# A change to a kernel

A Trainium2 kernel in raw Bass. Each change is traced through the code before it is run; then its result is given, and at the end why.

## The inputs

From the reference program:

~~~python
kernel_name = 'mk_xattn_ffn_d1_seqx_r4_3c2c3c'
~~~

The reference program's inputs, by name, type and shape:

~~~text
x: float32 [16, 256, 256]
ctx_1024: float32 [16, 256, 256]
L0_xattn_ifgate_w: float32 [16, 768]
L0_xattn_ifgate_b: float32 [16]
L0_xattn_outnorm_w: float32 [256]
L0_ffn_w1_w: float32 [1024, 256]
L0_ffn_w1_s: float32 [1024]
L0_ffn_w2_w: float32 [1024, 256]
L0_ffn_w2_s: float32 [1024]
L0_ffn_h1_w: float32 [1024, 1024]
L0_ffn_h1_s: float32 [1024]
L0_ffn_h2_w: float32 [1024, 1024]
L0_ffn_h2_s: float32 [1024]
L0_ffn_w3_w: float32 [256, 1024]
L0_ffn_w3_s: float32 [256]
~~~

## The kernel

This version passes the check below. Parts that the changes do not touch are left out, as marked.

~~~python
from contextlib import ExitStack
import numpy as np
import concourse.bass as bass
from concourse import mybir
ALU = mybir.AluOpType
ACT = mybir.ActivationFunctionType
AX = mybir.AxisListType
F32 = mybir.dt.float32
F32R = mybir.dt.float32r
BF16 = mybir.dt.bfloat16
I32 = mybir.dt.int32
P = 128
BATCH, SEQ, DIM = 16, 256, 256
# ... lines 14 to 16 left out
CH = DIM // P
# ... lines 18 to 29 left out
NT = W * SEQ
# ... lines 31 to 61 left out
def build(nc, x, ctx_tok, ctx_t, gate_w, gate_b, outnorm_w, w_cols, scales, w3_s, out):
    with ExitStack() as stack:
        def sb(name, shape, dt=F32):
            return stack.enter_context(nc.sbuf_tensor(name, shape, dt))
        def sem(name):
            return stack.enter_context(nc.semaphore(name))
# ... lines 68 to 72 left out
        z2_hi, z2_lo = h_hi[1][:, 0:CH], h_lo[1][:, 0:CH]
# ... lines 74 to 118 left out
        ps_f = stack.enter_context(nc.psum_tensor("ps_f", [P, 4, NT], F32))
# ... lines 120 to 250 left out
        def x1_first(q):
            return ps_f[:, q, 0:DIM]
        def x_landed(j):
            return s_xin[j % 2], 16 * (j // 2 + j % 2)
        def spread_out(h):
            return ps_f[:, h // 2, h % 2 * SEQ:(h % 2 + 1) * SEQ]
        def score_out(j, b, rowgrp):
            return ps_f[:, rowgrp] if first(j) and b else ps_a[:, rowgrp]
        def value_out(j, b, t):
            if first(j):
                return (ps_f if b else ps_a)[:, 2 + t, 0:HEADS * DV]
# ... lines 262 to 294 left out
        def _(sp):
# ... lines 296 to 313 left out
            def spread_max(j):
# ... lines 315 to 320 left out
                for b in range(W):
                    part = slice(b * HEADS, (b + 1) * HEADS)
# ... lines 323 to 409 left out
        def _(pool):
            pool.memset(gb_in[:], 0.0).then_inc(s_gb0, 1)
            def load_weights(loads):
                for n in loads:
                    layer, units = LOADS[n]
                    start = sum(u for _, u in LOADS[:n]) * UNIT
                    part = slice(start, start + units * UNIT)
# ... lines 417 to 424 left out
            def split_gate_weights():
# ... lines 426 to 430 left out
                for k, r0 in enumerate((ROW_G, ROW_FLOOR)):
                    at = slice(HEADS + r0, 2 * HEADS + r0)
                    pool.tensor_copy(gw_split[:, :, at], gw[:, :, k * HEADS:(k + 1) * HEADS]).then_inc(s_gw_split, 1)
                pool.wait_ge(s_gw_split, 2)
                for k, r0 in enumerate((ROW_G, ROW_FLOOR)):
                    at = slice(HEADS + r0, 2 * HEADS + r0)
                    low = slice(ROW_LOW + HEADS + r0, ROW_LOW + 2 * HEADS + r0)
# ... lines 438 to 502 left out
        def _(act):
# ... lines 504 to 564 left out
            def masked_decays(bank):
                act.wait_ge(s_spread, HEADS // 2 + bank + 1)
                for h in (2 * bank, 2 * bank + 1):
# ... lines 568 to 571 left out
                if bank % 2:
# ... lines 573 to 575 left out
                near = value_out(0, b, 0)
                act.activation(num[:].rearrange("p (b t e) -> p b t e", b=W, t=TILES)[:, b, 0], near, ACT.Copy).then_inc(done, 1)
                squares = h_sq.rearrange("p (b t h d) -> p b t h d", b=W, t=TILES, h=HEADS)[:, b, 0]
                act.activation(squares, near.rearrange("p (h e) -> p h e", e=DV)[:, :, 0:DH], ACT.Square).then_inc(s_square, 1)
            def first_num_square():
                act.wait_ge(s_num, 1)
                squares = h_sq.rearrange("p (b t h d) -> p b t h d", b=W, t=TILES, h=HEADS)[:, :, 1]
                both = heads.rearrange("p (b t h) e -> p b t h e", b=W, t=TILES)[:, :, 1, :, 0:DH]
                act.activation(squares, both, ACT.Square).then_inc(s_square, 1)
            def take_near(j):
                dst = num[:].rearrange("p (b t e) -> p b t e", b=W, t=TILES)[:, :, 0]
                act.wait_ge(s_pv, Q * j + W)
                act.activation(dst, ps_a[:, 2:4, 0:HEADS * DV], ACT.Copy).then_inc(s_near, 1)
            def root(n, logs, v, y):
                act.wait_ge(s_var, n + 1)
                act.activation(logs, v, ACT.Ln).then_inc(s_log, 1)
                act.wait_ge(s_log, n + 1)
                act.activation(y, logs, ACT.Exp, scale=-0.5).then_inc(s_root, 1)
            def keep_keys_part():
                act.wait_ge(s_keys_part, 1)
                act.activation(keys_part, gate_of(1)[0:GATE_COLS], ACT.Copy).then_inc(s_keys_kept, 1)
            def centre_first():
                act.wait_ge(s_mean, 1)
                for q in CENTRED:
                    act.activation(z2[:, q], x1_first(q), ACT.Identity, bias=minus_mean[:, q:q + 1]).then_inc(s_centred, 1)
            def scale_first():
                act.wait_ge(s_norm_root, 1)
                for n, q in enumerate(CENTRED):
                    act.wait_ge(s_centred, n + 1)
                    act.activation(z2[:, q], z2[:, q], ACT.Copy, scale=nw[:, 3, q:q + 1]).then_inc(s_z2_scaled, 1)
            def take_z2T(j):
                if first(j):
                    act.wait_ge(s_z2T_first, 1)
                    act.activation(z2_hi[:, 0], ps_a[:, 0], ACT.Copy).then_inc(s_z2hi_first, 1)
                    act.wait_ge(s_z2T, 1)
                    act.activation(z2_hi[:, 1], ps_a[:, 1], ACT.Copy).then_inc(s_z2hi, 1)
                    return
                act.wait_ge(s_z2T, j + 1)
                act.activation(z2_hi, ps_a[:, 0:CH], ACT.Copy).then_inc(s_z2hi, 1)
            def silu(i, m):
                bank = (turn_of(i) + 2 * m) % 4
                act.wait_ge(s_a, KH * i + m + 1)
                act.activation(work[:, m % 2], ps_f[:, bank], ACT.Silu, scale=scl[:, 0, m:m + 1]).then_inc(s_silu, 1)
            def hi_1(i, m):
                act.wait_ge(s_hf, KH * i + m + 1)
                act.activation(h_hi[0][:, m], work[:, 2 + m % 2], ACT.Copy).then_inc(s_hi1, 1)
            def gelu(i, layer, m):
                n = 2 * KH * i + KH * layer + m
                act.wait_ge(s_mm, n + 1)
                if layer == 0 and m < GELU:
                    act.wait_ge(s_lo1, KH * i + KH)
                else:
                    act.wait_ge(s_lo, n - GELU + 1)
                act.activation(work[:, m % GELU], ps_f[:, (turn_of(i) + m) % 4], ACT.Gelu,
                               scale=scl[:, 2 + layer, m:m + 1]).then_inc(s_gelu, 1)
                act.wait_ge(s_gelu, n + 1)
                if layer == 1 and m == 4 and isinstance(i, int) and i + 2 < PAIRS:
                    act.wait_ge(s_gate, i + 3)
                act.activation(h_hi[1 - layer][:, m], work[:, m % GELU], ACT.Copy).then_inc(s_hi, 1)
            def batch(i, a_stage, g_stage):
                j, g = i + 1, i + 2
                for m in range(KH):
                    silu(i, m)
                    if m >= 1:
                        hi_1(i, m - 1)
                    if first(i) and m == 3:
                        take_cols(1)
                hi_1(i, KH - 1)
                if a_stage:
                    decay_cols(j)
                    for b in range(W):
                        decays(j, b)
                for m in range(KH):
                    gelu(i, 0, m)
                    if a_stage and m == 5:
                        take_near(j)
                if g_stage:
                    split_keys(g)
                    take_zT(g)
                for m in range(KH):
                    gelu(i, 1, m)
                    if g_stage and m == 2:
                        take_gate_low(g)
                    if g_stage and m == 3:
                        soft_cap(g)
                        softplus(g)
                    if g_stage and m == 7:
                        take_cols(g)
                if a_stage:
                    take_z2T(j)
            act.dma_start(xs[0][:, TILES:Q], x[0][:, TILES:Q]).then_inc(s_x_first[1], 16)
            act.dma_start(ctxT(0), ctx_t[0]).then_inc(s_ctxT[0], 16)
            act.preload_act_table_set("natural_log_exp_and_others")
            root(0, nw[:, 1, 0:Q], nw[:, 0, 0:Q], nw[:, 3, 0:Q])
            act.preload_act_table_set("exp_and_others")
            take_zT(0)
            act.wait_ge(s_gb, 1)
            soft_cap(0)
            act.wait_ge(s_cleared, 2)
            softplus(0)
            keep_keys_part()
            take_cols(0)
            decay_cols(0)
            first_decays(0)
            masked_decays(0)
            first_decays(1)
            for bank in range(1, HEADS // 2):
                masked_decays(bank)
            act.wait_ge(s_gw_split, 4)
            first_near(0, s_near_first)
            first_near(1, s_near)
            first_num_square()
            take_zT(1)
            root(1, rms[:, 1, 0:Q * HEADS], rms[:, 0, 0:Q * HEADS], rms[:, 3, 0:Q * HEADS])
            act.preload_act_table_set("exp_and_others")
            soft_cap(1)
            softplus(1)
            root(2, nw[:, 1, 0:Q], nw[:, 0, 0:Q], nw[:, 3, 0:Q])
            centre_first()
            scale_first()
            take_z2T(0)
            act.preload_act_table_set("silu_and_others")
            act.wait_ge(s_scl, 16)
            for i in range(PAIRS):
                batch(i, i + 1 < PAIRS, i + 2 < PAIRS)
            def general_path(i):
                take_z2T(PAIRS + i)
                batch(PAIRS + i, False, False)
            if_general(act, general_path)
        @block.vector
        def _(dve):
            count = {}
            def link(chain, base, ins):
                count[chain] = count.get(chain, 0) + 1
                ins.then_inc(chain, 1)
                dve.wait_ge(chain, base + count[chain])
            def rsqrt(chain, base, tile, n):
                v, half, prod, y = (tile[:, k, 0:n] for k in range(4))
                link(chain, base, dve.tensor_scalar(half.bitcast(I32), v.bitcast(I32), 1, None, ALU.logical_shift_right))
                link(chain, base, dve.tensor_scalar(y.bitcast(I32), half.bitcast(I32), -1.0, float(RSQRT_SEED), ALU.mult, ALU.add))
                for _ in range(3):
                    link(chain, base, dve.tensor_tensor(prod, y, y, ALU.mult))
                    link(chain, base, dve.scalar_tensor_tensor(prod, prod, -0.5, v, ALU.mult, ALU.mult))
                    link(chain, base, dve.scalar_tensor_tensor(y, prod, 1.5, y, ALU.add, ALU.mult))
            def newton(tile, n, done=None):
                v, half, prod, y = (tile[:, k, 0:n] for k in range(4))
                link(s_lead, 0, dve.tensor_tensor(prod, y, y, ALU.mult))
                link(s_lead, 0, dve.scalar_tensor_tensor(prod, prod, -0.5, v, ALU.mult, ALU.mult))
                refined = dve.scalar_tensor_tensor(y, prod, 1.5, y, ALU.add, ALU.mult)
                if done is None:
                    link(s_lead, 0, refined)
                else:
                    refined.then_inc(done, 1)
                    dve.wait_ge(done, 1)
            def first_norm_stats(src):
                for q in range(Q):
                    dve.wait_ge(s_x_first[q // TILES], 16)
                    last = dve.bn_stats(stats[:, q], src[:, q])
                link(s_lead, 0, last)
                for q in range(Q):
                    last = dve.bn_aggr(mv[:, q], stats[:, q])
                link(s_lead, 0, last)
                dve.tensor_scalar(nw[:, 0, 0:Q], mv[:, :, 1], LN_EPS, None, ALU.add).then_inc(s_var, 1)
            def first_norm_apply(root, src, dst, done):
                dve.wait_ge(s_root, root + 1)
                newton(nw, Q)
                for q in range(Q):
# ... lines 743 to 778 left out
            def add_gate_low(j):
                dve.wait_ge(s_gate_low, j - W + 1)
                dve.tensor_tensor(gate_sum, gate_out[0:GATE_COLS], gate_low, ALU.add).then_inc(s_gate_sum, 1)
            def scan_f(j):
                dve.wait_ge(s_gact, GATE_STEPS * j + GATE_STEPS)
                n = SCAN_STEPS * j
                f = f_row
                dve.tensor_tensor_scan(f, f, f, 0.0, ALU.add, ALU.max).then_inc(s_scan, 1)
            def shift_g(j):
                n = SCAN_STEPS * j
                f = f_row
                dve.wait_ge(s_scan, n + 1)
                g = rows[ROW_G:ROW_G + BH]
                dve.scalar_tensor_tensor(g, g, CAP, f, ALU.mult, ALU.add).then_inc(s_scan, 1)
                dve.wait_ge(s_scan, n + 2)
# ... lines 794 to 877 left out
            def first_residual():
                dve.wait_ge(s_zT, 2)
                for q in range(Q):
                    at = slice(q * HEADS, (q + 1) * HEADS)
# ... lines 882 to 885 left out
            def keep_first_x1(half):
                dve.wait_ge(s_mixed, Q)
                dve.wait_ge(s_x1, Q)
                at = slice(half * TILES, (half + 1) * TILES)
                dve.tensor_tensor(xs[0][:, at], z[:, at], xs[0][:, at], ALU.add).then_inc(s_resid, 1 + half)
# ... lines 891 to 960 left out
            def take_z2T(j):
                if first(j):
                    dve.wait_ge(s_z2hi_first, 1)
                    dve.tensor_tensor(z2_lo[:, 0], ps_a[:, 0], z2_hi[:, 0].bitcast(F32), ALU.subtract).then_inc(s_z2lo_first, 1)
                    dve.wait_ge(s_z2hi, 1)
                    dve.tensor_tensor(z2_lo[:, 1], ps_a[:, 1], z2_hi[:, 1].bitcast(F32), ALU.subtract).then_inc(s_z2lo, 1)
                    return
                dve.wait_ge(s_z2hi, j + 1)
                dve.tensor_tensor(z2_lo, ps_a[:, 0:CH], z2_hi.bitcast(F32), ALU.subtract).then_inc(s_z2lo, 1)
            def swiglu(i, m):
                n = KH * i + m
                bank = (turn_of(i) + 2 * m + 1) % 4
# ... lines 973 to 976 left out
                dve.scalar_tensor_tensor(work[:, 2 + m % 2], ps_f[:, bank], scl[:, 1, m:m + 1], work[:, m % 2],
# ... lines 978 to 983 left out
                dve.tensor_tensor(h_lo[1 - layer][:, m], work[:, m % GELU], h_hi[1 - layer][:, m].bitcast(F32),
                                  ALU.subtract).then_inc(s_lo, 1)
            def finish(i):
                kept = resident(i)[:].rearrange("p (b t) d -> p b (t d)", b=W)
                scale = w3s_b[:].rearrange("p (o d) -> p o d", o=1).to_broadcast([P, TILES, DIM])
                if first(i):
                    dve.wait_ge(s_w3s, 16)
                for b in range(W):
                    dve.wait_ge(s_ymm, Q * i + W * TILES - W + b + 1)
                    bank = (turn_of(i) + b) % 4
                    dve.tensor_tensor(y_tmp[:, b].rearrange("p (t d) -> p t d", t=TILES),
                                      ps_f[:, bank].rearrange("p (t d) -> p t d", t=TILES), scale, ALU.mult).then_inc(s_ysc, 1)
                if isinstance(i, int):
                    dve.wait_ge(s_x1kept, 16 * i + 16)
                for b in range(W):
                    dve.wait_ge(s_ysc, W * i + b + 1)
                    dve.tensor_tensor(kept[:, b], y_tmp[:, b], kept[:, b], ALU.add).then_inc(s_y, 1)
            def decide():
                dve.wait_ge(s_inexact_all, 1)
                dve.tensor_scalar(general[:], ps_a[0:1, 0, 0:1], 0.0, None, ALU.is_gt).then_inc(s_general, 1)
            def finish_last(i):
                for q in range(Q):
                    b, t = q // TILES, q % TILES
                    at, bank = slice(t * DIM, (t + 1) * DIM), (turn_of(i) + q) % 4
                    dve.wait_ge(s_ymm, Q * i + q + 1)
                    if q == TILES:
                        decide()
                    scaled = dve.tensor_tensor(y_tmp[:, b, at], ps_f[:, bank, 0:DIM], w3s_b[:], ALU.mult)
                    if t:
                        scaled.then_inc(s_ysc, 1)
                        dve.wait_ge(s_ysc, W * i + b + 1)
                    else:
                        scaled.then_inc(s_tail_scaled, 1)
                        dve.wait_ge(s_tail_scaled, b + 1)
                        dve.wait_ge(s_x1kept, 16 * i + 16)
                    kept = resident(i)[:, q]
                    dve.tensor_tensor(kept, y_tmp[:, b, at], kept, ALU.add).then_inc(s_y if t else s_tail_y, 1)
            def compare(n):
                if n == 0:
                    for layer in range(LAYERS):
                        weights_in(dve, layer)
                dve.wait_ge(s_raw[n % RAW], 16 * (n // RAW) + 16)
                if n >= 2:
                    dve.wait_ge(s_inexact, n - 1)
                dve.scalar_tensor_tensor(marks(n), raw(n), 1.0, wgt[:, n * UNIT:(n + 1) * UNIT].bitcast(F32),
                                         ALU.mult, ALU.not_equal, accum_out=inexact[:, n:n + 1]).then_inc(s_inexact, 1)
            def sum_inexact():
                dve.wait_ge(s_inexact, UNITS)
                dve.tensor_reduce(inexact_sum[:], inexact[:], AX.X, ALU.add).then_inc(s_inexact_sum, 1)
            def batch(i, a_stage, g_stage, last=False):
                j, g = i + 1, i + 2
                for m in range(KH):
                    swiglu(i, m)
                    if first(i) and m < W:
                        keep_first_x1(m)
                    if m >= 1:
                        lo_1(i, m - 1)
                lo_1(i, KH - 1)
                if a_stage:
                    masks(j)
                    floors(j)
                    weigh_scores(j, 0)
                for m in range(KH):
                    lo(i, 0, m)
                    if a_stage and m == 1:
                        weigh_scores(j, 1)
                    if g_stage and m == 3:
                        norm_1_stats(g)
                    if g_stage and m == 4:
                        norm_rsqrt(s_norm1, g)
                        norm_1_apply(g)
                    if a_stage and m == 5:
                        take_state(j)
                    if a_stage and m == 6:
                        take_far(j)
                    if a_stage and m == 7:
                        take_num(j)
                        mix_divide(j)
                    if last:
                        compare(COMPARED_BEFORE_LAST + m)
                if a_stage:
                    mix_square(j)
                    mix_rsqrt(j)
                    residual(j)
                    norm_2_stats(j, xs[j % 2])
                for m in range(KH):
                    lo(i, 1, m)
                    if a_stage and m == 1:
                        norm_rsqrt(s_norm2, j)
                        norm_2_apply(j, xs[j % 2])
                    if g_stage and m == 2:
                        add_gate_low(g)
                    if g_stage and m == 3:
                        scan_f(g)
                        shift_g(g)
                    if g_stage and m == 4:
                        scan_m(g)
                    if last:
                        compare(COMPARED_BEFORE_LAST + KH + m)
                    elif a_stage and not g_stage and m >= KH - COMPARED_BEFORE_LAST:
                        compare(m - KH + COMPARED_BEFORE_LAST)
                if last:
                    sum_inexact()
                if a_stage:
                    take_z2T(j)
                if last:
                    finish_last(i)
                else:
                    finish(i)
            dve.memset(rows[:], 0.0).then_inc(s_cleared, 1)
            dve.memset(state[:, 0:2 * SEQ], 0.0).then_inc(s_cleared, 1)
            first_norm_stats(xs[0])
            first_norm_apply(0, xs[0], z, s_z_first)
            dve.wait_ge(s_const, 16)
            dve.tensor_scalar(gb[:], gb_in[:], 1.0 / CAP, None, ALU.mult).then_inc(s_gb, 1)
            norm_1_stats(1)
            norm_rsqrt(s_norm1, 1)
            norm_1_apply(1)
            scan_f(0)
            shift_g(0)
            scan_m(0)
            dve.wait_ge(s_ident, 8)
            first_masks()
            floors(0)
            weigh_scores(0, 0)
            take_state(0)
            weigh_scores(0, 1)
            take_far(0)
            first_num(0)
            first_num(1)
            first_divide()
            first_reduce(0)
            first_reduce(1)
            first_mix()
            first_residual()
            first_norm_2_stats()
            scan_f(1)
            first_norm_2_apply()
            shift_g(1)
            running_max(1)
            take_z2T(0)
            offsets(1)
            dve.wait_ge(s_scl, 16)
            for i in range(PAIRS):
                batch(i, i + 1 < PAIRS, i + 2 < PAIRS, last=i == PAIRS - 1)
            def general_path(i):
                g = PAIRS + i
                dve.wait_ge(s_x1in, 16 * i + 16)
                norm_2_stats(g, xs[0])
                norm_rsqrt(s_norm2, g)
                norm_2_apply(g, xs[0])
                take_z2T(g)
                batch(g, False, False)
            if_general(dve, general_path)
        @block.tensor
        def _(pe):
            def turn(src, to, done):
                for c in range(CH):
                    for q in range(Q):
                        last = pe.transpose(to[:, c, q * P:(q + 1) * P], src[:, q, c * P:(c + 1) * P], ident[:])
                last.then_inc(done, 1)
            def turn_z(j):
                pe.wait_ge(s_z, j)
                if j >= 2:
                    pe.wait_ge(s_num, j)
                else:
                    pe.wait_ge(s_far, j)
                turn(z, ps_a[:, 0:CH], s_zT)
            def turn_first(src, ready, half_done, done):
                for q in range(Q):
                    pe.wait_ge(ready, q + 1)
                    for c in range(CH):
                        last = pe.transpose(ps_a[:, c, q * P:(q + 1) * P], src[:, q, c * P:(c + 1) * P], ident[:])
                        if q == Q - 1:
                            last.then_inc(done if c else half_done, 1)
            def turn_z2(j):
                pe.wait_ge(s_z2, j)
                if isinstance(j, int) and 0 < j < PAIRS - 1:
                    pe.wait_ge(s_zhi, j)
                turn(z2, ps_a[:, 0:CH], s_z2T)
            def plain_gates(j, source, base):
                to = gate_of(j)[0:GATE_COLS]
                for c in range(CH):
                    if first(j) and base == 0:
                        pe.wait_ge(s_zTe if c else s_zTe_first, 1)
                    for b in range(W):
                        at = slice(HEADS * (1 - b), HEADS * (1 - b) + GATE_COLS)
# ... lines 1171 to 1173 left out
            def plain_gates_keys(j):
                pe.wait_ge(s_gw_plain, 3)
                pe.wait_ge(s_ctxT[j], 16)
                if j:
                    to = gate_of(1)[0:GATE_COLS]
                    for c in range(CH):
                        for b in range(W):
                            at = slice(HEADS * (1 - b), HEADS * (1 - b) + GATE_COLS)
# ... lines 1182 to 1223 left out
            def gates(j):
# ... lines 1225 to 1229 left out
                for b in range(W):
                    at = slice(HEADS * (1 - b), HEADS * (1 - b) + SPLIT_COLS)
# ... lines 1232 to 1236 left out
                for b in range(W):
                    at = slice(HEADS * (1 - b), HEADS * (1 - b) + SPLIT_COLS)
# ... lines 1239 to 1245 left out
                for t in range(TILES):
                    last = pe.transpose(rows_out[:, t * ROWS:(t + 1) * ROWS], rows[:, t * P:(t + 1) * P], ident[0:ROWS, 0:ROWS])
                last.then_inc(s_colT, 1)
            def scores(j, b):
                if b == 0:
                    pe.wait_ge(s_zTe, j + 1)
                    pe.wait_ge(s_cols, j + 1)
                    reuse(pe, s_z2lo, j)
                    reuse(pe, s_num, j)
                elif first(j):
                    pe.wait_ge(s_exp, EXP_STEPS)
                else:
                    pe.wait_ge(s_smat, SMAT_STEPS * j + ROWGRP)
                for t in range(TILES):
                    for c in range(CH):
                        for r in range(ROWGRP):
                            d = slice(r * DH, (r + 1) * DH)
                            col = (c * TILES + t) * P
                            at = slice((b * TILES + t) * P, (b * TILES + t + 1) * P)
                            last = pe.matmul(score_out(j, b, r)[:, col:col + P], ctxT(j)[d, c, at], zT(j)[d, c, at], start=True, stop=True)
                last.then_inc(s_qk, 1)
            def make_state(j):
                pe.wait_ge(s_kwt, j + 1)
                pe.wait_ge(s_smat, SMAT_STEPS * j + (ROWGRP if first(j) else SMAT_STEPS))
                for b in range(W):
                    for h in range(HEADS):
                        strip = slice(h % ROWGRP * DH, (h % ROWGRP + 1) * DH)
                        last = pe.matmul(ps_a[strip, b, h * DV:(h + 1) * DV], k_wt[:, b, h, :],
                                         v_aug[:, b * TILES, h, :], start=True, stop=True)
                last.then_inc(s_st, 1)
            def values_of_head(j, b, h, t):
                for n in range(STRIPS):
                    strip = slice(n * STRIP, (n + 1) * STRIP)
                    last = pe.matmul(value_out(j, b, t)[strip, h * DV:(h + 1) * DV], decay_of(b, h, t)[:, strip],
                                     v_aug[:, b * TILES + t, h, :], start=True, stop=True)
                return last
            def first_values(b, part):
                pe.wait_ge(s_smat, ROWGRP * b + 2 * part + 2)
                for r in FIRST_WEIGHED[2 * part:2 * part + 2]:
                    for h in (r, r + ROWGRP):
                        for t in range(TILES):
                            if (b, part) == (0, 1):
                                for n in range(W):
                                    strip = slice(n * P // W, (n + 1) * P // W)
                                    last = pe.matmul(value_out(0, b, t)[strip, h * DV:(h + 1) * DV], decay_of(b, h, t)[:, strip],
                                                     v_aug[:, b * TILES + t, h, :], start=True, stop=True)
                            else:
                                last = values_of_head(0, b, h, t)
                last.then_inc(s_pv, 1)
            def values(j, t, b):
                if t == 1:
                    pe.wait_ge(s_near, j + 1)
                for h in range(HEADS):
                    last = values_of_head(j, b, h, t)
                last.then_inc(s_pv, 1)
            def read_state(j):
                pe.wait_ge(s_state, j + 1)
                for b in range(W):
                    at = slice((b * TILES + 1) * P, (b * TILES + 2) * P)
                    for c in range(CH):
                        n = ROWGRP * DV
                        last = pe.matmul(ps_a[:, b, c * n:(c + 1) * n], zT(j)[:, c, at],
                                         state[:, (b * CH + c) * n:(b * CH + c + 1) * n], start=True, stop=True)
                last.then_inc(s_farmm, 1)
            def columns(u, col, width, as_is):
                if as_is:
                    slot = ORDER.index(u) % STAGE
                    return stage[:, slot * UNIT + col:slot * UNIT + col + width]
                return wgt[:, u * UNIT + col:u * UNIT + col + width]
            def moving(a, as_is):
                return a.bitcast(F32) if as_is else a
            def swiglu(i, m, as_is):
                bank = (turn_of(i) + 2 * m) % 4
                if m == 1:
                    reuse(pe, s_ysc, W * i)
                if m >= 2:
                    pe.wait_ge(s_hf, KH * i + m - 1)
                per = KH // N_W1
                for half, base in enumerate((UNIT_W1, UNIT_W2)):
                    if as_is and m % per == 0:
                        pe.wait_ge(*unit_landed(i - PAIRS, base + m // per))
                    for c in range(CH):
                        w = columns(base + m // per, (m % per * CH + c) * P, P, as_is)
                        pe.matmul(ps_f[:, bank + half], w, moving(z2_hi[:, c], as_is), start=(c == 0), stop=False)
                        last = pe.matmul(ps_f[:, bank + half], w, moving(z2_lo[:, c], as_is), start=False, stop=(c == CH - 1))
                    last.then_inc(s_ab if half else s_a, 1)
            def first_swiglu():
                for part, landed in ((z2_hi, (s_z2hi_first, s_z2hi)), (z2_lo, (s_z2lo_first, s_z2lo))):
                    for c in range(CH):
                        pe.wait_ge(landed[c], 1)
                        for half, base in enumerate((UNIT_W1, UNIT_W2)):
                            last = pe.matmul(ps_f[:, half], columns(base, c * P, P, False), part[:, c],
                                             start=(part is z2_hi and c == 0), stop=(part is z2_lo and c == CH - 1))
                            if part is z2_lo and c == CH - 1:
                                last.then_inc(s_ab if half else s_a, 1)
            def hidden(i, layer, m, ks, as_is):
                group = KH * layer + m
                unit = UNIT_H1 + group
                bank = (turn_of(i) + m) % 4
                if ks[0] == 0:
                    if as_is:
                        pe.wait_ge(*unit_landed(i - PAIRS, unit))
                    if group < 4:
                        pe.wait_ge(s_hf, KH * i + 7 + group // 2)
                    else:
                        pe.wait_ge(s_gelu, 2 * KH * i + group - 3)
                for k in ks:
                    if m < 2:
                        if layer == 0:
                            pe.wait_ge(s_lo1, KH * i + k + 1)
                        else:
                            pe.wait_ge(s_lo, 2 * KH * i + k + 1)
                    w = columns(unit, k * P, P, as_is)
                    pe.matmul(ps_f[:, bank], w, moving(h_hi[layer][:, k], as_is), start=(k == 0), stop=False)
                    last = pe.matmul(ps_f[:, bank], w, moving(h_lo[layer][:, k], as_is), start=False, stop=(k == KH - 1))
                if ks[-1] == KH - 1:
                    last.then_inc(s_mm, 1)
            def hidden_layer(i, layer, as_is, between, within, after):
                for k in range(KH - 1):
                    for m in range(2):
                        hidden(i, layer, m, (k,), as_is)
                    between(k)
                for m in range(2):
                    hidden(i, layer, m, range(KH - 1, KH), as_is)
                    after(m)
                for m in range(2, KH):
                    hidden(i, layer, m, range(KH // 2), as_is)
                    within(m)
                    hidden(i, layer, m, range(KH // 2, KH), as_is)
                    after(m)
            def count_inexact():
                pe.wait_ge(s_inexact_sum, 1)
                pe.matmul(ps_a[0:1, 0, 0:1], inexact_sum[:], ones[:], start=True, stop=True).then_inc(s_inexact_all, 1)
            def project(i, as_is, final):
                per = UNIT // DIM
                def part(b, t, ks):
                    q = b * TILES + t
                    n = q if final else b
                    bank, col = (turn_of(i) + n) % 4, 0 if final else t * DIM
                    for k in ks:
                        if as_is and k % per == 0:
                            pe.wait_ge(*unit_landed(i - PAIRS, UNIT_W3 + k // per))
                        pe.wait_ge(s_lo, 2 * KH * i + KH + max(k + 1, 5 + n))
                        w = columns(UNIT_W3 + k // per, k % per * DIM, DIM, as_is)
                        to = ps_f[:, bank, col:col + DIM]
                        pe.matmul(to, moving(h_hi[0][:, k, q * P:(q + 1) * P], as_is), w, start=(k == 0), stop=False)
                        last = pe.matmul(to, moving(h_lo[0][:, k, q * P:(q + 1) * P], as_is), w, start=False, stop=(k == KH - 1))
                    return last
                if final:
                    for t in range(TILES):
                        part(0, t, range(KH - 1))
                    for t in range(TILES):
                        part(0, t, range(KH - 1, KH)).then_inc(s_ymm, 1)
                    count_inexact()
                    for t in range(TILES):
                        part(1, t, range(KH)).then_inc(s_ymm, 1)
                    return
                for b in range(W):
                    part(b, 0, range(KH - 1))
                for b in range(W):
                    part(b, 0, range(KH - 1, KH)).then_inc(s_ymm, 1)
                for b in range(W):
                    part(b, 1, range(KH)).then_inc(s_ymm, 1)
            def batch(i, a_stage, g_stage, as_is=False, last=False):
                j, g = i + 1, i + 2
                if as_is:
                    pe.wait_ge(s_y, W * i)
                weights_in(pe, 0)
# ... lines 1414 to 1417 left out
                for m in range(1 if first(i) else 0, KH):
                    swiglu(i, m, as_is)
# ... lines 1420 to 1430 left out
                def after_3(m):
                    if g_stage and m == 2:
# ... lines 1433 to 1435 left out
                    if g_stage and m == 7:
# ... lines 1437 to 1444 left out
                def between_3(k):
                    if g_stage and k == 3:
# ... lines 1447 to 1450 left out
                hidden_layer(i, 0, as_is, between_2, within_2, after_2)
                weights_in(pe, 2)
                hidden_layer(i, 1, as_is, between_3, within_3, after_3)
                weights_in(pe, 3)
                project(i, as_is, last)
            def keep_clock(products, bank):
                for _ in range(products):
                    pe.matmul(bank[:, 0:P], ident[:], ident[:], start=True, stop=True)
            def keep_clock_wide(products, bank):
                moving_in = ident[:].rearrange("p (o n) -> p o n", o=1).to_broadcast([P, NT // P, P])
                for _ in range(products):
                    pe.matmul(bank.rearrange("p (o n) -> p o n", o=NT // P), ident[:], moving_in, start=True, stop=True)
            pe.wait_ge(s_ident, 5)
            keep_clock_wide(2, ps_f[:, 3])
            keep_clock(2, ps_f[:, 3])
            plain_gates_keys(0)
            turn_first(z, s_z_first, s_zT_first, s_zT)
            keep_clock(2, ps_f[:, 3])
            plain_gates_normed(0)
            plain_gates_keys(1)
            keep_clock_wide(2, ps_f[:, 3])
            keep_clock(2, ps_f[:, 3])
# ... lines 1473 to 1479 left out
            for bank in range(HEADS // 2):
                pe.wait_ge(s_mask, bank + 1)
                spread_maxima(1, 2 * bank)
                if bank == 1:
# ... lines 1484 to 1503 left out
            def general_path(i):
                turn_z2(PAIRS + i)
                batch(PAIRS + i, False, False, as_is=True)
# ... lines 1507 to 1545 left out
~~~

## The check

Each version is built for the chip and then run in the instruction-level simulator with its race detector on. The run must end, and the outputs must be finite and agree with the reference within bounds. A version can fail by a data race, a semaphore race, a deadlock, NaN or inf, wrong values, a read of memory that it has not written, or a refusal by the build. The simulator fills memory that was never written with NaN and refuses most reads of bytes that still belong to an earlier tile. The race detector takes semaphore waits and drains, with what follows from them, as order. Queue order serves between TensorE's matmuls and transposes, except in the row-tile case below; on another engine it does not order a compute instruction's write after an earlier compute instruction's read, whatever the distance. It also counts as data races, when nothing orders them, two engines on one PSUM bank and 32-partition quadrant, reads included; two matmuls from different row tiles of one tiling mode into one bank and quadrant; and two Pool instructions in which different Q7 cores both read or both write the same 16 partitions, the cores being counted from each operand's start partition. A wait on an engine's compute instruction covers its earlier compute instructions. Most reads of SBUF or PSUM bytes last written under another tensor's name are refused, padding included.

## Change 1, to the kernel above

~~~diff
--- before.py
+++ after.py
@@ -1326,8 +1326,10 @@
                         pe.wait_ge(*unit_landed(i - PAIRS, base + m // per))
                     for c in range(CH):
                         w = columns(base + m // per, (m % per * CH + c) * P, P, as_is)
-                        pe.matmul(ps_f[:, bank + half], w, moving(z2_hi[:, c], as_is), start=(c == 0), stop=False)
-                        last = pe.matmul(ps_f[:, bank + half], w, moving(z2_lo[:, c], as_is), start=False, stop=(c == CH - 1))
+                        for r in range(2):
+                            rows_ = slice(64 * r, 64 * r + 64)
+                            pe.matmul(ps_f[:, bank + half], w[rows_], moving(z2_hi[rows_, c], as_is), start=(c == 0 and r == 0), stop=False)
+                            last = pe.matmul(ps_f[:, bank + half], w[rows_], moving(z2_lo[rows_, c], as_is), start=False, stop=(c == CH - 1 and r == 1))
                     last.then_inc(s_ab if half else s_a, 1)
             def first_swiglu():
                 for part, landed in ((z2_hi, (s_z2hi_first, s_z2hi)), (z2_lo, (s_z2lo_first, s_z2lo))):
~~~

### Trace

1. The diff has one hunk, in the tensor-engine `swiglu(i, m, as_is)`. Each pair of full-height matmuls (K = 128 partitions, hi then lo) becomes four matmuls over `rows_ = slice(0, 64)` and `slice(64, 128)`. Touched: `ps_f[:, bank + half]` (a [128, 512] fp32 bank), `w`, `z2_hi`, `z2_lo`, and the start/stop flags. The increment on `last`, `s_ab if half else s_a`, stays.

2. Shapes. `w = columns(...)` is a [128, 128] slice of `wgt` or `stage`, so `w[rows_]` is [64, 128]. `z2_hi = h_hi[1][:, 0:CH]` is indexed [128, CH, NT], with NT = W * SEQ = 512 (W = 2 follows from the [P, 4, NT] tensor having one 2 KiB bank per index). `z2_hi[rows_, c]` gives [64, 512]. Both operands start at partition 0 or at 64, equal within each matmul, and the output spans 128 partitions from 0. Legal in size: K = 64, M = 128, N = 512.

3. Arithmetic. The contraction over 128 rows splits into rows 0..63 and 64..127, for c = 0, 1 and hi/lo. The sum has 8 terms, the same products as the former 4 full ones. Precision does not move beyond fp32 rounding order.

4. Flags. For c = 0, r = 0 the hi matmul has `start=True`, the lo one has start False. For r = 1, `start=(c == 0 and r == 0)` is False, so it accumulates. `stop` is True only for c = 1, r = 1, lo. One start and one stop per group; the start covers all four quadrants of the bank, so the written bits are complete. In queue order the values would be right.

5. Does the tile position change? The Trainium skill's TensorE page says the row of the tile position comes from where `lhsT`/`rhs` start in SBUF. With K = 64, r = 0 starts at partition 0 and r = 1 at partition 64: row groups {0, 1} and {2, 3}, two different row tiles of one tiling mode (64 rows by 128 columns).

6. Is there a wait between them? For i = 0, m = 1 (batch starts at `range(1 if first(i) else 0, KH)`), bank = (turn_of(0) + 2) % 4. The body of `for r in range(2)` holds only two matmuls; the waits (`reuse(pe, s_ysc, W * i)`, `pe.wait_ge(s_hf, ...)`, `unit_landed`) stand before the c loop. The r = 0 lo matmul and the r = 1 hi matmul are adjacent, both writing `ps_f[:, bank + half]`, partitions 0..127, columns 0..511. No semaphore or drain is in between, and only the last matmul of the half increments anything.

7. Does queue order close it? The PSUM page states that two TensorE writes from different row tiles of one tiling mode into one bank and quadrant collide: error 1004 at 4 or more fp32 columns, here 512. The check's terms likewise exempt row tiles from queue order and count two matmuls from different row tiles into one bank and quadrant as a data race. Completion in program order, also stated for matmuls, does not stop the overlap in execution, since row tiles run concurrently.

8. Could existing code do the same safely? `scores` uses `ctxT(j)[d, c, at]` with 32-row strips, yet sends each `r` to `score_out(j, b, r)`, which is `ps_a[:, rowgrp]` or `ps_f[:, rowgrp]`: one bank per row group. That separation is what the changed loop lacks; both values of r use one bank.

9. Remaining places. The `s_a` and `s_ab` counts stay one per (m, half), so `silu` waiting `KH * i + m + 1` still matches. A wait on the last matmul covers the earlier ones, so the readers of the bank are ordered. `z2_hi` and `z2_lo` writers have been waited for as before: nothing moved. `first_swiglu` for m = 0 is unchanged at full height. The tail between the c = 0, r = 1 lo matmul and c = 1, r = 0 hi also alternates row tiles, a second instance per group.

10. Build question: could K = 64 with M = 128 be refused? The operand starts 0 and 64 are among the permitted 0/32/64/96, and `scores` already uses row groups with a 128-column output. Nothing printed refuses it.

11. Weighing: no deadlock, no unwritten read, flags and values sound. The unordered pair from row tiles 0 and 64 in one bank occurs on every schedule at the first changed call, i = 0, m = 1, half 0. The forecast is a data race report of the PSUM bank kind.

Verdict before the run: it fails with a data race (chance of passing: 4 in 100).

### Result

The version failed with a data race.

~~~text
PsumBankConflict: PSUM bank conflict (core 0): PE WRITE(ps_f) and the earlier PE WRITE(ps_f) both use PSUM bank 2, partitions 0-31, and nothing orders them: the earlier instruction is PE instruction #271 and engine PE is only synchronized with PE instructions through #259. PSUM collision: two Tensor Engine matmuls from different row tiles (stationary operands at SBUF partitions 0 and 64, tiling mode 64x128) write the same PSUM bank quadrant (partitions 0-127 and 0-127) without ordering. The PE array runs different row tiles of one tiling mode concurrently; on trn2 this is NRT error 1004 (PSUM_COLLISION) at 4 or more fp32 columns per matmul and silently wrong sums at 1-2 columns.
Prior Instruction I-4981 :  PE Matmult out=[dt.float32@ps_f_set+1024:[[2048, 128], [1, 512]]] in=[dt.float32r@h_lo1_set:[[4096, 64], [1, 512]], dt.float32r@wgt_set+256:[[22528, 64], [1, 128]]] start_tensor_calc=False stop_tensor_calc=False tile_size=(64, 128) tile_position=(0, 0) 
Current Instruction I-4982 :  PE Matmult out=[dt.float32@ps_f_set+1024:[[2048, 128], [1, 512]]] in=[dt.float32r@h_hi1_set+262144:[[4096, 64], [1, 512]], dt.float32r@wgt_set+1442048:[[22528, 64], [1, 128]]] start_tensor_calc=False stop_tensor_calc=False tile_size=(64, 128) tile_position=(64, 0) 
~~~

## Trying a fix

Step 6 found this pair: #271 (I-4981) is the r = 0 lo matmul and I-4982 the r = 1 hi matmul, c = 0, bank 2, tiles 0 and 64. A completion wait can separate the tiles; with `r` outermost, one per half also removes step 9's second alternation.

~~~diff
--- before.py
+++ after.py
@@ -66,4 +66,5 @@
         def sem(name):
             return stack.enter_context(nc.semaphore(name))
+        s_row_tile = sem("s_row_tile")
         x1_kept = nc.dram_tensor("x1_kept", [PAIRS, P, Q, DIM], F32, kind="Internal").ap()
         m_rows = nc.dram_tensor("m_rows", [BH, SEQ], F32, kind="Internal").ap()
@@ -1325,8 +1326,11 @@
                     if as_is and m % per == 0:
                         pe.wait_ge(*unit_landed(i - PAIRS, base + m // per))
-                    for c in range(CH):
-                        w = columns(base + m // per, (m % per * CH + c) * P, P, as_is)
-                        for r in range(2):
-                            rows_ = slice(64 * r, 64 * r + 64)
+                    for r in range(2):
+                        rows_ = slice(64 * r, 64 * r + 64)
+                        if r:
+                            last.then_inc(s_row_tile, 1)
+                            pe.wait_ge(s_row_tile, 2 * KH * i + 2 * m + half - 1)
+                        for c in range(CH):
+                            w = columns(base + m // per, (m % per * CH + c) * P, P, as_is)
                             pe.matmul(ps_f[:, bank + half], w[rows_], moving(z2_hi[rows_, c], as_is), start=(c == 0 and r == 0), stop=False)
                             last = pe.matmul(ps_f[:, bank + half], w[rows_], moving(z2_lo[rows_, c], as_is), start=False, stop=(c == CH - 1 and r == 1))
~~~

The wait completes all row-0 matmuls before row tile 64 starts; the next half uses another bank, and reuse at m + 2 follows `s_hf`. The count starts at 1 for i = 0, m = 1, half 0, because `first_swiglu` adds none, and advances by one per half, the general path included. Flags still open and close once. The risks are one more semaphore and left-out code that treats semaphores specially; both look small. Chance of passing: 88 in 100.

The patched version passed the check.

The run confirms the patch, though not on a chip. It cures the fault: each half waits once, on its last row-0 matmul, before row tile 64 writes the same bank. It gives up any overlap of the two row tiles within a half but keeps the 64-row split. That reuse at m + 2 follows `s_hf` rests partly on left-out lines of the vector engine's `swiglu`. No other printed place needs mending.

## Why change 1 failed

The deciding rule is in the PSUM page of the Trainium skill, the check's terms and the message: queue order does not serve between different row tiles of one tiling mode on one bank and quadrant. Before the change, full-height `w` and `moving(z2_hi[:, c], as_is)` kept all 128 rows in one row tile, so queue order sufficed. A chip would be harmed: the page gives error 1004 at four or more fp32 columns, and these matmuls write 512 (not run on a chip).

The trace in hindsight. The forecast before the first run was right. Steps 5 to 7 decided it, and they hold: starts 0 and 64, one bank, no wait, and no protection from queue order. The message confirms NT = 512 (row 2048 = 4 × 512) and settles the open `turn_of(0)` as 0 modulo 4, by bank 2. It also closes step 10's doubt: the build accepted the 64-row operands. Step 8's "32-row strips" rests on `DH`, whose definition is left out; its point, one bank per `r`, stands in the printed `score_out`. Step 9's extra alternation, c = 0 r = 1 to c = 1 r = 0, is the same fault; the patched version removes it by putting `r` outermost. The trace leaves out a third alternation per half, from the r = 0 lo matmul to the r = 1 hi matmul at c = 1; the patched version leaves one alternation, and the wait orders it.

To carry over. When a matmul's contraction is split over partition ranges that start in different row groups, check that the pieces do not write one PSUM bank and quadrant without a wait or an explicit drain between them, because TensorE queue order does not cover different row tiles of one tiling mode.
